# A change to a kernel

A Trainium2 kernel in Tile. Each change is traced through the code before it is run; then its result is given, and at the end why.

## The inputs

From the reference program:

~~~python
kernel_name = 'mk_seq_postln_d2_jaxref_r8_07a1cf'
~~~

The reference program's inputs, by name, type and shape:

~~~text
L0_attn_x: float32 [2, 1024, 128]
L0_attn_mask: bool [256, 256]
L0_attn_Wq: float32 [128, 128]
L0_attn_Wk: float32 [128, 128]
L0_attn_Wv: float32 [128, 128]
L0_attn_Wout: float32 [128, 128]
L0_ffn_wqkv: float32 [2, 128, 1536]
L0_ffn_q_scale: float32 [2, 64]
L0_ffn_k_scale: float32 [2, 64]
L0_ffn_wo: float32 [2, 512, 128]
L0_ffn_ln_g: float32 [2, 128]
L0_ffn_ln_b: float32 [2, 128]
L0_ffn_w1: float32 [2, 128, 682]
L0_ffn_b1: float32 [2, 682]
L0_ffn_w2: float32 [2, 341, 128]
L0_ffn_b2: float32 [2, 128]
L1_attn_Wq: float32 [2, 128, 128]
L1_attn_Wk: float32 [128, 128]
L1_attn_Wv: float32 [128, 128]
L1_attn_Wo: float32 [128, 256]
L1_ffn_gate_w: float32 [128, 8]
L1_ffn_fc_w: float32 [8, 128, 512]
L1_ffn_proj_w: float32 [8, 512, 128]
~~~

## The kernel

This version passes the check below. Parts that the changes do not touch are left out, as marked.

~~~python
from contextlib import ExitStack
import concourse.bass as bass
import concourse.tile as tile
from concourse import mybir
from concourse._compat import with_exitstack
F32 = mybir.dt.float32
AF = mybir.ActivationFunctionType
ALU = mybir.AluOpType
AX = mybir.AxisListType
P = 128
B = 2
T = 1024
D = 128
NBLK = 2
NT = 4
# ... lines 16 to 24 stand in the diff
    blocks = [(b, hf) for hf in range(NBLK) for b in range(B)]
    cp = ctx.enter_context(tc.tile_pool(name="const", bufs=1))
    xp = ctx.enter_context(tc.tile_pool(name="x", bufs=3))
    sp = ctx.enter_context(tc.tile_pool(name="small", bufs=3))
    psum = {}
    def big(name):
        return psum["b"].tile([P, 1024], F32, tag="big", name=name)
    def acc_bank(name):
        return psum["1"].tile([P, 512], F32, tag="acc", name=name)
    def one_bank(name):
        return psum["1"].tile([P, 512], F32, tag="one", name=name)
    cst = cp.tile([P, C_ALL], F32, name="cst")
    nc.sync.dma_start(cst[:, :C_BAND], a["cst"][:, :C_BAND])
    x = {}
    for b, hf in blocks:
        x[b, hf] = xp.tile([P, NT, D], F32, tag=f"x{b}{hf}", name=f"x0_{b}{hf}")
    for hf in range(NBLK):
        nc.sync.dma_start(
            x[0, hf], a["x"][0, hf * 512 : (hf + 1) * 512].rearrange("(t p) d -> p t d", p=P)
        )
    wa = cp.tile([P, 4, D], F32, name="wa")
    for n, w in enumerate(("Wq", "Wk", "Wv", "Wout")):
        nc.scalar.dma_start(wa[:, n, :], a[w])
    for hf in range(NBLK):
        nc.sync.dma_start(
            x[1, hf], a["x"][1, hf * 512 : (hf + 1) * 512].rearrange("(t p) d -> p t d", p=P)
        )
    nc.sync.dma_start(cst[:, C_BAND:], a["cst"][:, C_BAND:])
# ... lines 53 to 69 stand in the diff
        for i in range(n):
# ... lines 71 to 82 stand in the diff
            return psm.tile([P, 1024], F32, tag="mm", bufs=2, name=name)
        def exp_tile(name):
            return psm.tile([P, 512], F32, tag="ee", bufs=3, name=name)
        def acc_tile(name):
            return psm.tile([P, 512], F32, tag="aa", bufs=1, name=name)
        wpad = pool.tile([P, 2, 4, 4, 32], F32, name="wpad")
        nc.gpsimd.memset(wpad, 0.0)
        for n in range(2):
            nc.gpsimd.tensor_copy(
                wpad[:, n, :, :, 0:8].rearrange("p g h d -> p (g h) d"),
                wa[:, n, :].rearrange("p (h d) -> p h d", d=8),
            )
        nms = []
        for n in range(2):
            nm = pool.tile([P, 4, 4, 32], F32, name=f"nm{n}")
            nc.gpsimd.memset(nm, 0.0)
            nms.append(nm)
        vps = []
        for b in range(B):
            vp = pool.tile([P, 8, 16, 32], F32, name=f"vp{b}")
            nc.gpsimd.memset(vp, 1.0)
            vps.append(vp)
        xTs, zs, qks = {}, {}, {}
        def prepare_batch(b):
# ... lines 107 to 109 left out
            nc.scalar.copy(xT[:, :512], ps[:, :512])
            nc.vector.tensor_copy(xT[:, 512:], ps[:, 512:])
            xTs[b] = xT
            zs[b] = pool2.tile([P, 8, D], F32, tag="z", name=f"z{b}")
# ... lines 114 to 125 left out
        def project(u):
            b, g = divmod(u, 4)
            qT = pool2.tile([P, T], F32, tag="qT", name=f"qT{u}", bufs=3)
            kT = pool2.tile([P, T], F32, tag="kT", name=f"kT{u}", bufs=3)
            qks[u] = (qT, kT)
            for hf in range(2):
                for n, o in enumerate((qT, kT)):
                    part = o[:, hf * 512 : (hf + 1) * 512]
                    ps = exp_tile("ps_qk")
                    nc.tensor.matmul(
                        ps, wpad[:, n, g].rearrange("p h d -> p (h d)"),
                        xTs[b][:, hf * 512 : (hf + 1) * 512], start=True, stop=True,
                    )
                    if n == 0:
                        nc.scalar.activation(part, ps, AF.Copy, scale=8.0 ** -0.5)
                    else:
                        nc.scalar.activation(part, ps, AF.Identity, bias=onerow)
                    yield
        mxs = {}
        def max_matmuls(m, h):
            qT, kT = qks[m // 2]
# ... lines 147 to 150 left out
            for j in range(2):
                r = 32 * (2 * pair + j)
                nc.tensor.matmul(
                    s[:, j * 512 : (j + 1) * 512],
                    qT[r : r + 32, qt * P : (qt + 1) * P],
                    kT[r : r + 32, kh * 512 : (kh + 1) * 512],
# ... lines 157 to 168 left out
        def max_shift(m):
            qT, _ = qks[m // 2]
# ... lines 171 to 175 left out
        def exp_matmuls(m, h):
            qT, kT = qks[m // 2]
# ... lines 178 to 181 left out
            for j in range(2):
                head = 2 * (1 - pair) + j
# ... lines 184 to 196 left out
        def values_matmuls(m, kt):
# ... lines 198 to 206 left out
            if kt == 7:
                av = pool2.tile([P, 512], F32, tag="av", name="av")
                nc.scalar.copy(av, accs.pop(m))
                avs[m] = av
        avs = {}
        def values_divide(m):
            b, g = divmod(m // 2, 4)
            qh = m % 2
            av = avs.pop(m)
            ps = acc_tile("ps_av")
            transpose_tiles(ps, lambda i: av[:, i * P : (i + 1) * P], 4)
            psv = ps.rearrange("p (t h d) -> p t h d", t=4, h=4)
            rd = sp.tile([P, 4, 4], F32, tag="rd", name="rd")
            nc.vector.reciprocal(rd, psv[:, :, :, 8])
            nc.vector.tensor_mul(
# ... lines 222 to 224 left out
                psv[:, :, :, 0:8],
                rd.unsqueeze(3).to_broadcast([P, 4, 4, 8]),
            )
        def finish_batch(b):
# ... lines 229 to 231 left out
            nc.scalar.copy(zT[:, :512], ps[:, :512])
# ... lines 233 to 239 left out
            for hf in range(NBLK):
                y = xp.tile([P, NT, D], F32, tag="y", bufs=2, name=f"y{b}{hf}")
                nc.vector.scalar_tensor_tensor(
                    y.rearrange("p t d -> p (t d)"),
                    x[b, hf].rearrange("p t d -> p (t d)"), 2.0,
                    ps[:, hf * 512 : (hf + 1) * 512], ALU.mult, ALU.add,
                )
                xn = xp.tile([P, NT, D], F32, tag=f"x{b}{hf}", name=f"x1_{b}{hf}")
                layernorm(xn, y, NT)
                x[b, hf] = xn
        also = {}
        def at(step, f, *args):
            also.setdefault(step, []).append((f, args))
        UNITS, LATE = 16, 16 + AHEAD
        for m in range(UNITS):
            if m % 8 == 0 and m:
                at(16 * m - 14, prepare_batch, m // 8)
                at(16 * m - 4, prepare_values, m // 8)
            if m % 2 == 0 and m:
                parts = []
                for k in range(4):
                    at(16 * m - 10 + 2 * k, lambda parts=parts, u=m // 2: next(
                        parts[0] if parts else parts.append(project(u)) or parts[0], None))
            at(16 * m + 16, max_row, m)
            at(16 * m + 18, max_shift, m)
            for kt in range(8):
                at(LATE + 16 * m + 2 * kt + 5, values_matmuls, m, kt)
            at(LATE + 16 * m + 20, values_divide, m)
            if m % 8 == 7:
                at(LATE + 16 * m + 22, finish_batch, m // 8)
        prepare_batch(0)
        for _ in project(0):
            pass
        prepare_values(0)
        for t in range(LATE + 16 * UNITS + 24):
# ... lines 275 to 277 left out
            ss = exp_matmuls(me, he) if 0 <= me < UNITS else None
            if s is not None:
                max_reduce(m, h, s)
            if ss is not None:
                exp_apply(me, he, ss)
            for f, args in also.pop(t, ()):
                f(*args)
        assert not also
    HID = 341
    CH = [(0, 128), (128, 128), (256, 85)]
    def load_local(pool, layer):
        w = {}
        for name, shape in (
# ... lines 291 to 297 stand in the diff
            nc.sync.dma_start(w["sc"][:, 0, n, :], row.to_broadcast([P, 64]))
            nc.sync.dma_start(w["sc"][:, 1, n, 0:32], row[:, 32:64].to_broadcast([P, 32]))
            nc.sync.dma_start(w["sc"][:, 1, n, 32:64], row[:, 0:32].to_broadcast([P, 32]))
        nc.sync.dma_start(w["wo"], a["wo"][layer].rearrange("(c p) d -> p c d", p=P))
        nc.sync.dma_start(w["w1"], a["w1"][layer])
        for c, (c0, m) in enumerate(CH):
            nc.sync.dma_start(w["w2"][:m, c, :], a["w2"][layer, c0 : c0 + m, :])
            for n in range(2):
                nc.sync.dma_start(
                    w["b1"][:m, n, c : c + 1],
                    a["b1"][layer, n * HID + c0 : n * HID + c0 + m].unsqueeze(1),
                )
        nc.sync.dma_start(w["b2"], a["b2"][layer : layer + 1, :].to_broadcast([P, D]))
# ... lines 311 to 512 stand in the diff
        for b, hf in blocks:
            xb = x[b, hf]
            ps = one_bank("ps_xTc")
            transpose_tiles(ps, lambda i: xb[:, i, :], NT)
            xT = pool2.tile([P, 512], F32, tag="xTc", name="xTc")
            nc.scalar.copy(xT, ps)
            y = xp.tile([P, NT, D], F32, tag="y", bufs=2, name=f"yc{b}{hf}")
            for i in range(NT):
                t = hf * NT + i
                ps = big("ps_qkv")
                nc.tensor.matmul(
                    ps[:, :512], xT[:, i * P : (i + 1) * P], wc, start=True, stop=True
                )
                nc.scalar.copy(vs[b][:, t, :], ps[:, 384:512])
                q4 = ps[:, :384].rearrange("p (n s d) -> p n s d", n=3, s=2)
                t1 = pool2.tile([P, 3, 2, 64], F32, tag="t1c", name="t1c")
                t2 = pool2.tile([P, 3, 2, 64], F32, tag="t2c", name="t2c")
                nc.vector.tensor_mul(
                    t1.rearrange("p n s d -> p (n s) d"),
                    q4.rearrange("p n s d -> p (n s) d"),
                    cs[:, t, 0, :].unsqueeze(1).to_broadcast([P, 6, 64]),
                )
                nc.vector.tensor_mul(
                    t2.rearrange("p n s d -> p (n s) d"),
                    q4.rearrange("p n s d -> p (n s) d"),
                    cs[:, t, 1, :].unsqueeze(1).to_broadcast([P, 6, 64]),
                )
                rot = pool2.tile([P, 3, 2, 64], F32, tag="rotc", name="rotc")
                nc.gpsimd.tensor_sub(rot[:, :, 0, :], t1[:, :, 0, :], t2[:, :, 1, :])
                nc.gpsimd.tensor_add(rot[:, :, 1, :], t1[:, :, 1, :], t2[:, :, 0, :])
                ps = one_bank("ps_rotc")
                transpose_tiles(ps, lambda n: rot[:, n].rearrange("p s d -> p (s d)"), 3)
                qT = pool2.tile([P, 2, P], F32, tag="qTc", name="qTc")
                nc.scalar.activation(
                    qT.rearrange("p n q -> p (n q)"), ps[:, :256], AF.Copy, scale=float(D) ** -0.5
                )
                nc.vector.tensor_copy(kTs[b][:, t * P : (t + 1) * P], ps[:, 256:384])
                n_k = (t + 1) * P
                pc = pool2.tile([P, 2, T], F32, tag="pc", name="pc")
                sums = sp.tile([P, 2], F32, tag="sumc", name="sumc")
                nmx = sp.tile([P, 2], F32, tag="nmxc", name="nmxc")
                for n in range(2):
                    ps = big("ps_sc")
                    for k0 in range(0, n_k, 512):
                        k1 = min(k0 + 512, n_k)
                        nc.tensor.matmul(
                            ps[:, k0:k1], qT[:, n, :], kTs[b][:, k0:k1], start=True, stop=True
                        )
                    nc.vector.tensor_add(ps[:, n_k - P : n_k], ps[:, n_k - P : n_k], causal)
                    nc.vector.tensor_reduce(
                        nmx[:, n : n + 1], ps[:, :n_k], AX.X, ALU.max, negate=True
                    )
                    nc.scalar.activation(
                        pc[:, n, :n_k], ps[:, :n_k], AF.Exp,
                        bias=nmx[:, n : n + 1], accum_out=sums[:, n : n + 1],
                    )
                nc.vector.reciprocal(sums, sums)
                pT = pool2.tile([P, 8, 2, P], F32, tag="pTc", name="pTc")
                for k0 in range(0, t + 1, 4):
                    k1 = min(k0 + 4, t + 1)
                    ps = big("ps_pTc")
# ... lines 574 to 578 left out
                    copy = nc.scalar.copy if k0 else nc.vector.tensor_copy
                    copy(
                        pT[:, k0:k1].rearrange("p k n q -> p (k n q)"), ps[:, : 256 * (k1 - k0)]
                    )
                ot = acc_bank("ps_oc")
                for kt in range(t + 1):
                    nc.tensor.matmul(
                        ot[:, :256], vs[b][:, kt, :], pT[:, kt].rearrange("p n q -> p (n q)"),
                        start=(kt == 0), stop=(kt == t),
                    )
                oT = pool2.tile([P, 2, P], F32, tag="oTc", name="oTc")
                nc.scalar.copy(oT.rearrange("p n q -> p (n q)"), ot[:, :256])
                ps = one_bank("ps_woc")
                for n in range(2):
                    nc.tensor.matmul(
                        ps[:, n * P : (n + 1) * P], oT[:, n, :], woc[:, n, :],
# ... lines 595 to 605 left out
    def experts(pool2, gate, fc, proj):
        for b, hf in blocks:
            xb = x[b, hf]
# ... lines 609 to 611 left out
            nc.scalar.copy(xT, ps)
            ps = one_bank("ps_gate")
# ... lines 614 to 619 left out
            rev = revidx.unsqueeze(1).to_broadcast([P, NT, 8])
            def wide(v):
                return v.unsqueeze(2).to_broadcast([P, NT, 8])
            def tile8(tag):
                return sp.tile([P, NT, 8], F32, tag=tag, name=tag)
            def tile1(tag):
                return sp.tile([P, NT], F32, tag=tag, name=tag)
            mx = tile1("g_mx")
            nc.vector.reduce_max(mx, lg, axis=AX.X)
            ex = tile8("g_ex")
            nc.vector.tensor_sub(ex, lg, wide(mx))
            nc.scalar.activation(ex, ex, AF.Exp)
            def best(n):
                m = tile1(f"g_m{n}")
                nc.vector.reduce_max(m, ex, axis=AX.X)
# ... lines 635 to 637 left out
                at = tile1(f"g_at{n}")
                nc.vector.reduce_max(at, oh, axis=AX.X)
                nc.vector.tensor_tensor(oh, oh, wide(at), ALU.is_equal)
# ... lines 641 to 648 left out
            nc.vector.reciprocal(m1, m1)
            nc.vector.tensor_mul(won1, won1, wide(m1))
            ps = one_bank("ps_gT")
# ... lines 652 to 654 left out
            nc.scalar.copy(wT, ps[:8, :])
            oT = acc_bank("ps_moe")
            for e in range(8):
                psw = one_bank("ps_we")
                nc.tensor.matmul(
                    psw, cst[:8, C_SEL + e * P : C_SEL + (e + 1) * P], wT, start=True, stop=True
# ... lines 661 to 663 left out
                for f2 in range(2):
                    ps = big("ps_fc")
# ... lines 666 to 671 left out
                    g = pool2.tile([P, 2, 512], F32, tag="gm", name="gm", bufs=3)
                    nc.scalar.activation(g.rearrange("p f n -> p (f n)"), ps, AF.Gelu)
                    nc.vector.tensor_mul(g, g, we.unsqueeze(1).to_broadcast([P, 2, 512]))
                    for f in range(2):
                        first, last = e + f2 + f == 0, e == 7 and f2 + f == 2
                        nc.tensor.matmul(
                            oT, proj[:, e, 2 * f2 + f, :], g[:, f, :], start=first, stop=last
                        )
            oS = pool2.tile([P, 512], F32, tag="oS", name="oS")
            nc.scalar.copy(oS, oT)
            ps = one_bank("ps_om")
            transpose_tiles(ps, lambda i: oS[:, i * P : (i + 1) * P], NT)
            y = xp.tile([P, NT, D], F32, tag="y", bufs=2, name=f"ym{b}{hf}")
            nc.vector.tensor_add(y, ps.rearrange("p (t d) -> p t d", d=D), xb)
            xn = xp.tile([P, NT, D], F32, tag=f"x{b}{hf}", name=f"x4_{b}{hf}")
            layernorm(xn, y, NT)
            x[b, hf] = xn
    def store():
        for b, hf in blocks:
            nc.sync.dma_start(
# ... lines 692 to 698 stand in the diff
    nc.sync.dma_start(wc, a["wc"])
    cs = wl.tile([P, 8, 2, 64], F32, name="cs")
    nc.sync.dma_start(cs, a["cs"].rearrange("(t p) s d -> p t s d", p=P))
    woc = wl.tile([P, 2, D], F32, name="woc")
# ... lines 703 to 708 stand in the diff
        tc.tile_pool(name="psm", bufs=1, space=bass.MemoryType.PSUM) as psm,
# ... lines 710 to 719 stand in the diff
    for e in range(8):
        nc.sync.dma_start(fc[:, e, :], a["fc_w"][e])
        nc.sync.dma_start(proj[:, e], a["proj_w"][e].rearrange("(c p) d -> p c d", p=P))
    with tc.tile_pool(name="c1", bufs=1) as p1, tc.tile_pool(name="c2", bufs=2) as p2:
        second_attention(p1, p2, wc, woc, cs)
    with tc.tile_pool(name="m2", bufs=2) as p2:
        experts(p2, gate, fc, proj)
    store()
def _constants():
    import numpy as np
    f = np.float32
    cst = np.zeros((P, C_ALL), f)
    i = np.arange(P)
# ... lines 733 to 742 stand in the diff
    for e in range(8):
        cst[e, C_SEL + e * P : C_SEL + (e + 1) * P] = 1.0
    t = np.arange(T, dtype=f)
    half = np.arange(0, 64, 2, dtype=f)
    freqs = t[:, None] * (f(1.0) / f(10000.0) ** (half / f(64)))[None]
    base = (half + f(0.4 * 64)) / f(1.4 * 64)
    scale = base[None] ** ((t - f(T // 2)) / f(32))[:, None]
    cos, sin = np.cos(freqs), np.sin(freqs)
    tab = np.zeros((T, 2, 2, 64), f)
    for n, s in enumerate((scale * f(8.0), f(1.0) / scale)):
        tab[:, 0, n, :32] = tab[:, 0, n, 32:] = cos * s
        tab[:, 1, n, 32:] = sin * s
        tab[:, 1, n, :32] = -sin * s
    pos = np.arange(0, D, 2, dtype=f)
    ang = t[:, None] * (f(10000.0) ** (f(-2.0) * pos / f(D)))[None]
    cs = np.stack([np.cos(ang), np.sin(ang)], axis=1).astype(f)
    return {"cst": cst, "tab": tab, "cs": cs}
_PLAIN = {
    "x": "L0_attn_x", "Wq": "L0_attn_Wq", "Wk": "L0_attn_Wk", "Wv": "L0_attn_Wv", "Wout": "L0_attn_Wout",
    "wqkv": "L0_ffn_wqkv", "q_scale": "L0_ffn_q_scale", "k_scale": "L0_ffn_k_scale", "wo": "L0_ffn_wo",
    "ln_g": "L0_ffn_ln_g", "ln_b": "L0_ffn_ln_b", "w1": "L0_ffn_w1", "b1": "L0_ffn_b1",
    "w2": "L0_ffn_w2", "b2": "L0_ffn_b2",
    "gate_w": "L1_ffn_gate_w", "fc_w": "L1_ffn_fc_w", "proj_w": "L1_ffn_proj_w",
}
def kernel(**inputs):
    import numpy as np
    import concourse.bacc as bacc
    from concourse.bass_utils import run_bass_kernel_spmd
    data = {k: np.asarray(inputs[name]) for k, name in _PLAIN.items()}
    even_odd = np.concatenate([np.arange(0, D, 2), np.arange(1, D, 2)])
    wq, wk = np.asarray(inputs["L1_attn_Wq"]), np.asarray(inputs["L1_attn_Wk"])
    data["wc"] = np.concatenate(
        [wq[0].T[:, even_odd], wq[1].T[:, even_odd], wk.T[:, even_odd], np.asarray(inputs["L1_attn_Wv"]).T],
        axis=1,
    )
    data["woc"] = np.asarray(inputs["L1_attn_Wo"]).T
# ... lines 779 to 781 left out
    for k, v in data.items():
        v = np.ascontiguousarray(v)
        arrays[f"in_{k}"] = v
        aps[k] = nc.dram_tensor(f"in_{k}", v.shape, mybir.dt.from_np(v.dtype), kind="ExternalInput").ap()
    out = nc.dram_tensor("out", (B, T, D), F32, kind="ExternalOutput").ap()
# ... lines 787 to 790 left out
~~~

## The check

Each version is built for the chip and then run in the instruction-level simulator with its race detector on. The run must end, and the outputs must be finite and agree with the reference within bounds. A version can fail by a data race, a semaphore race, a deadlock, NaN or inf, wrong values, a read of memory that it has not written, or a refusal by the build. The simulator fills memory that was never written with NaN and refuses most reads of bytes that still belong to an earlier tile. Tile gives a tile its slot at its first write; tiles of one tag take their slots in the order in which the code first writes them, while other ready work may be reordered; a deadlock over slots is found when the kernel is built.

## Change 1, to the kernel above

~~~diff
--- before.py
+++ after.py
@@ -16,9 +16,9 @@
 EPS = 1e-5
 MASKED = -1.0e30
 C_ID, C_SH, C_CARRY, C_BAND, C_BAND0, C_CAUSAL, C_REV, C_ONE, C_SEL = (
-    0, 128, 256, 384, 576, 768, 896, 904, 905,
+    0, 128, 256, 384, 512, 640, 768, 776, 777,
 )
-C_ALL = 905 + 8 * 128
+C_ALL = 777 + 8 * 128
 @with_exitstack
 def transformer_kernel(ctx: ExitStack, tc: tile.TileContext, a, out):
     nc = tc.nc
@@ -53,17 +53,17 @@
     ident = cst[:, C_ID : C_ID + P]
     shift = cst[:, C_SH : C_SH + P]
     carry = cst[:, C_CARRY : C_CARRY + P]
-    band = cst[:, C_BAND : C_BAND + 192]
-    band0 = cst[:, C_BAND0 : C_BAND0 + 192]
+    band = cst[:, C_BAND : C_BAND + P]
+    band0 = cst[:, C_BAND0 : C_BAND0 + P]
     causal = cst[:, C_CAUSAL : C_CAUSAL + P]
     revidx = cst[:, C_REV : C_REV + 8]
     onerow = cst[:, C_ONE : C_ONE + 1]
-    eps = cp.tile([P, 1], F32, name="eps")
-    nc.vector.memset(eps, EPS)
+    neghalf = cp.tile([P, 1], F32, name="neghalf")
+    nc.vector.memset(neghalf, -0.5)
     def transpose_tiles(ps, src, n):
         for i in range(n):
             nc.tensor.transpose(ps[:, i * P : (i + 1) * P], src(i), ident)
-    def layernorm(o, y, n):
+    def norm_factors(y, n):
         st = sp.tile([P, n, 6], F32, tag="ln_st", name="ln_st")
         mv = sp.tile([P, n, 2], F32, tag="ln_mv", name="ln_mv")
         rs = sp.tile([P, n], F32, tag="ln_rs", name="ln_rs")
@@ -71,12 +71,17 @@
             nc.vector.bn_stats(st[:, i, :], y[:, i, :])
         for i in range(n):
             nc.vector.bn_aggr(mv[:, i, :], st[:, i, :])
-        nc.scalar.activation(rs, mv[:, :, 1], AF.Sqrt, bias=eps)
-        nc.vector.reciprocal(rs, rs)
+        nc.gpsimd.tensor_scalar_add(rs, mv[:, :, 1], EPS)
+        nc.gpsimd.tensor_tensor(rs, rs, neghalf.to_broadcast([P, n]), ALU.pow)
+        return mv, rs
+    def norm_apply(o, y, factors, n):
+        mv, rs = factors
         for i in range(n):
             nc.vector.tensor_scalar(
                 o[:, i, :], y[:, i, :], mv[:, i, 0:1], rs[:, i : i + 1], ALU.subtract, ALU.mult
             )
+    def layernorm(o, y, n):
+        norm_apply(o, y, norm_factors(y, n), n)
     AHEAD = 6
     def first_attention(pool, pool2, psm):
         def max_tile(name):
@@ -291,7 +296,7 @@
             ("wqkv", [P, 1536]), ("wo", [P, 4, D]), ("w1", [P, 2 * HID]), ("w2", [P, 3, D]),
             ("b1", [P, 2, 3]), ("b2", [P, D]), ("lng", [P, 1]), ("lnb", [P, 1]), ("sc", [P, 2, 2, 64]),
         ):
-            w[name] = pool.tile(shape, F32, tag=name, name=f"{name}_{layer}")
+            w[name] = pool.tile(shape, F32, tag=f"{name}{layer}", name=f"{name}_{layer}")
         nc.sync.dma_start(w["wqkv"], a["wqkv"][layer])
         for n, s in enumerate(("q_scale", "k_scale")):
             row = a[s][layer : layer + 1, :]
@@ -311,202 +316,303 @@
         nc.sync.dma_start(w["lng"], a["ln_g"][layer].unsqueeze(1))
         nc.sync.dma_start(w["lnb"], a["ln_b"][layer].unsqueeze(1))
         return w
-    def local_layers(pool, pool2, wpool, w, tab):
-        pms = []
-        for n in range(2):
-            pm = pool.tile([P, 8, 256], F32, name=f"pm{n}")
-            nc.gpsimd.memset(pm, 0.0)
-            pms.append(pm)
+    def local_layers(pool, pool2, psl, ws, tab):
+        def double(name):
+            return psl.tile([P, 1024], F32, tag="d", bufs=3, name=name)
+        def single(name):
+            return psl.tile([P, 512], F32, tag="s", bufs=2, name=name)
         x_in = dict(x)
+        tabls = []
         for layer in range(2):
-            if layer:
-                w = load_local(wpool, layer)
-            tabl = pool2.tile([P, 8, 2, 2, 64], F32, tag="tabl", name=f"tabl{layer}", bufs=1)
+            tabl = tab if layer else pool.tile([P, 8, 2, 2, 64], F32, name="tabl0")
             nc.gpsimd.tensor_mul(
                 tabl.rearrange("p t a b d -> p t (a b d)"),
                 tab.rearrange("p t a b d -> p t (a b d)"),
-                w["sc"].rearrange("p a b d -> p (a b d)").unsqueeze(1).to_broadcast([P, 8, 256]),
-            )
-            hTs, kTs, vs, x1s = {}, {}, {}, {}
-            for b, hf in blocks:
-                local_block(pool2, w, tabl, pms, b, hf, hTs, kTs, vs, x1s)
-        for b, hf in blocks:
+                ws[layer]["sc"].rearrange("p a b d -> p (a b d)").unsqueeze(1).to_broadcast([P, 8, 256]),
+            )
+            tabls.append(tabl)
+        vbufs, vhbufs = [], []
+        for n in range(5):
+            v = pool.tile([P, 8, 65], F32, name=f"vb{n}")
+            nc.gpsimd.memset(v[:, :, 64:65], 1.0)
+            vbufs.append(v)
+        for n in range(5):
+            vhbufs.append(pool.tile([P, 8, 65], F32, name=f"vh{n}"))
+        N = 32
+        tiles = [(layer, b, t) for layer in range(2) for t in range(8) for b in range(B)]
+        hTs, x1s, lasts, st = {}, {}, {}, [{} for _ in range(N)]
+        def head(layer, b, hf):
+            xb = x[b, hf]
+            hT = pool2.tile([P, 513], F32, tag="hT", name="hT", bufs=4)
+            ps = single("ps_hT")
+            transpose_tiles(ps, lambda i: xb[:, i, :], NT)
+            nc.scalar.copy(hT[0:64, 0:512], ps[0:64, :])
+            nc.vector.tensor_copy(hT[64:128, 1:513], ps[64:128, :])
+            if hf == 0:
+                nc.gpsimd.memset(hT[64:128, 0:1], 0.0)
+            else:
+                nc.gpsimd.tensor_copy(hT[64:128, 0:1], hTs[layer, b, 0][64:128, 512:513])
+            hTs[layer, b, hf] = hT
+            x1s[layer, b, hf] = xp.tile([P, NT, D], F32, tag=f"x{b}{hf}", name=f"xl_{b}{hf}")
+        ffs = {}
+        def ff_shift(layer, b, hf):
+            x1 = x1s[layer, b, hf]
+            sh = single("ps_sh")[:, :256].rearrange("p (t d) -> p t d", d=64)
+            nc.tensor.matmul(sh, shift, x1[:, :, 64:128], start=True, stop=False)
+            nc.tensor.matmul(sh[:, 1:4, :], carry, x1[:, 0:3, 64:128], start=False, stop=(hf == 0))
+            if hf:
+                nc.tensor.matmul(
+                    sh[:, 0, :], carry, lasts[layer, b], start=False, stop=True
+                )
+            else:
+                lasts[layer, b] = pool2.tile([P, 64], F32, tag="last", name="last", bufs=4)
+                nc.gpsimd.tensor_copy(lasts[layer, b], x1[:, 3, 64:128])
+            h = pool2.tile([P, NT, D], F32, tag="h", name="h")
+            nc.gpsimd.tensor_copy(h[:, :, 0:64], x1[:, :, 0:64])
+            nc.vector.tensor_copy(h[:, :, 64:128], sh)
+            ffs[layer, b, hf] = {"h": h, "ln": norm_factors(h, NT)}
+        def ff_norm(layer, b, hf):
+            f, w = ffs[layer, b, hf], ws[layer]
+            norm_apply(f["h"], f["h"], f["ln"], NT)
+            ps = single("ps_hn")
+            transpose_tiles(ps, lambda i: f["h"][:, i, :], NT)
+            hnT = pool2.tile([P, 512], F32, tag="hnT", name="hnT")
+            nc.scalar.activation(hnT, ps, AF.Identity, scale=w["lng"], bias=w["lnb"])
+            xb2 = pool2.tile([P, NT, D], F32, tag="xb2", name="xb2", bufs=2)
+            nc.gpsimd.tensor_add(xb2, x1s[layer, b, hf], w["b2"].unsqueeze(1).to_broadcast([P, NT, D]))
+            f["hnT"], f["xb2"], f["mts"] = hnT, xb2, []
+        def ff_in(layer, b, hf, c):
+            f, w = ffs[layer, b, hf], ws[layer]
+            c0, m = CH[c]
+            ps = double("ps_w1")
+            for n in range(2):
+                nc.tensor.matmul(
+                    ps[:m, n * 512 : (n + 1) * 512],
+                    w["w1"][:, n * HID + c0 : n * HID + c0 + m], f["hnT"], start=True, stop=True,
+                )
+            gl = pool2.tile([P, 512], F32, tag="gl", name="gl", bufs=1)
+            nc.scalar.activation(gl[:m], ps[:m, 512:], AF.Gelu, bias=w["b1"][:m, 1, c : c + 1])
+            mt = pool2.tile([P, 512], F32, tag=f"mt{c}", name=f"mt{c}", bufs=1)
+            nc.vector.scalar_tensor_tensor(
+                mt[:m], ps[:m, :512], w["b1"][:m, 0, c : c + 1], gl[:m], ALU.add, ALU.mult
+            )
+            f["mts"].append(mt)
+        def ff_out(layer, b, hf):
+            f, w = ffs.pop((layer, b, hf)), ws[layer]
+            ps = single("ps_w2")
+            for i in range(NT):
+                for c, (c0, m) in enumerate(CH):
+                    nc.tensor.matmul(
+                        ps[:, i * P : (i + 1) * P], f["mts"][c][:m, i * P : (i + 1) * P],
+                        w["w2"][:m, c, :], start=(c == 0), stop=(c == 2),
+                    )
+            x2 = xp.tile([P, NT, D], F32, tag=f"x{b}{hf}", name=f"xf_{b}{hf}")
+            nc.vector.tensor_add(x2, ps.rearrange("p (t d) -> p t d", d=D), f["xb2"])
+            x[b, hf] = x2
+        def last_norm(b, hf):
             y = xp.tile([P, NT, D], F32, tag="y", bufs=2, name=f"yl{b}{hf}")
             nc.gpsimd.tensor_add(y, x[b, hf], x_in[b, hf])
             xn = xp.tile([P, NT, D], F32, tag=f"x{b}{hf}", name=f"x2_{b}{hf}")
             layernorm(xn, y, NT)
             x[b, hf] = xn
-    def local_block(pool2, w, tabl, pms, b, hf, hTs, kTs, vs, x1s):
-        xb = x[b, hf]
-        hT = pool2.tile([P, 513], F32, tag="hT", name="hT", bufs=4)
-        ps = one_bank("ps_hT")
-        transpose_tiles(ps, lambda i: xb[:, i, :], NT)
-        nc.scalar.copy(hT[0:64, 0:512], ps[0:64, :])
-        nc.vector.tensor_copy(hT[64:128, 1:513], ps[64:128, :])
-        if hf == 0:
-            nc.gpsimd.memset(hT[64:128, 0:1], 0.0)
-        else:
-            nc.gpsimd.tensor_copy(hT[64:128, 0:1], hTs[b][64:128, 512:513])
-        hTs[b] = hT
-        ss = sp.tile([P, NT, 16], F32, tag="ss", name="ss")
-        raws = []
-        for i in range(NT):
-            hTi = hT[:, i * P : (i + 1) * P]
-            ps = big("ps_qk2")
-            for n in range(2):
-                nc.tensor.matmul(
-                    ps[:, n * 512 : (n + 1) * 512], hTi, w["wqkv"][:, n * 512 : (n + 1) * 512],
+        def project(n):
+            layer, b, t = tiles[n]
+            s, w = st[n], ws[layer]
+            s["hT"] = hTs[layer, b, t // NT][:, t % NT * P : (t % NT + 1) * P]
+            ps = double("ps_qk2")
+            for k in (1, 0):
+                nc.tensor.matmul(
+                    ps[:, k * 512 : (k + 1) * 512], s["hT"], w["wqkv"][:, k * 512 : (k + 1) * 512],
                     start=True, stop=True,
                 )
-            raw = pool2.tile([P, 1024], F32, tag="raw", name="raw", bufs=6)
-            nc.scalar.copy(raw, ps)
-            sq = pool2.tile([P, 1024], F32, tag="t2", name="sq")
-            nc.gpsimd.tensor_mul(sq, raw, raw)
-            nc.vector.reduce_sum(ss[:, i, :], sq.rearrange("p (h d) -> p h d", d=64), axis=AX.X)
-            raws.append(raw)
-        rn = sp.tile([P, NT, 16], F32, tag="rn", name="rn")
-        nc.scalar.activation(rn, ss, AF.Sqrt)
-        nc.vector.tensor_scalar_max(rn, rn, 1e-12)
-        nc.vector.reciprocal(rn, rn)
-        x1 = xp.tile([P, NT, D], F32, tag=f"x{b}{hf}", name=f"xl_{b}{hf}")
-        for i in range(NT):
-            t = hf * NT + i
-            raw = raws[i]
-            raw3 = raw.rearrange("p (h d) -> p h d", d=64)
-            nc.vector.tensor_mul(raw3, raw3, rn[:, i, :].unsqueeze(2).to_broadcast([P, 16, 64]))
-            raw4 = raw.rearrange("p (n h d) -> p n h d", n=2, d=64)
-            t2 = pool2.tile([P, 2, 8, 64], F32, tag="t2", name="t2")
+            s["raw"] = pool2.tile([P, 1024], F32, tag="raw", name="raw", bufs=2)
+            s["t1"] = pool2.tile([P, 2, 8, 64], F32, tag="t1", name="t1", bufs=3)
+            for k in (1, 0):
+                nc.scalar.copy(s["raw"][:, k * 512 : (k + 1) * 512], ps[:, k * 512 : (k + 1) * 512])
+            for k in (1, 0):
+                nc.vector.tensor_mul(
+                    s["t1"][:, k], ps[:, k * 512 : (k + 1) * 512].rearrange("p (h d) -> p h d", d=64),
+                    tabls[layer][:, t, 0, k, :].unsqueeze(1).to_broadcast([P, 8, 64]),
+                )
+            s["sq"] = pool2.tile([P, 1024], F32, tag="sq", name="sq", bufs=1)
+            nc.scalar.activation(s["sq"], s["raw"], AF.Square)
+            s["t2"] = pool2.tile([P, 2, 8, 64], F32, tag="t2", name="t2", bufs=2)
+            raw4 = s["raw"].rearrange("p (n h d) -> p n h d", n=2, d=64)
             for lo, hi in ((0, 32), (32, 0)):
                 nc.gpsimd.tensor_mul(
-                    t2[:, :, :, lo : lo + 32],
+                    s["t2"][:, :, :, lo : lo + 32],
                     raw4[:, :, :, hi : hi + 32],
-                    tabl[:, t, 1, :, lo : lo + 32].unsqueeze(2).to_broadcast([P, 2, 8, 32]),
-                )
-            t1 = pool2.tile([P, 2, 8, 64], F32, tag="t1", name="t1")
-            nc.vector.tensor_mul(
-                t1, raw4, tabl[:, t, 0, :, :].unsqueeze(2).to_broadcast([P, 2, 8, 64])
-            )
-            rot = t1.rearrange("p n h d -> p (n h d)")
-            nc.vector.tensor_add(rot, rot, t2.rearrange("p n h d -> p (n h d)"))
-            ps = big("ps_rot")
-            transpose_tiles(ps, lambda j: rot[:, j * P : (j + 1) * P], 8)
-            qT = pool2.tile([P, 4, P], F32, tag="qT2", name="qT2")
-            nc.scalar.copy(qT.rearrange("p c q -> p (c q)"), ps[:, :512])
-            kT = pool2.tile([P, 4, 192], F32, tag="kT2", name="kT2", bufs=4)
-            nc.vector.tensor_copy(
-                kT[:, :, 64:192], ps[:, 512:].rearrange("p (c k) -> p c k", c=4)
-            )
-            if t == 0:
+                    tabls[layer][:, t, 1, :, lo : lo + 32].unsqueeze(2).to_broadcast([P, 2, 8, 32]),
+                )
+        def project_v(n):
+            layer, b, t = tiles[n]
+            s = st[n]
+            ps = single("ps_v2")
+            nc.tensor.matmul(ps, s["hT"], ws[layer]["wqkv"][:, 1024:1536], start=True, stop=True)
+            s["v"], s["vh"] = vbufs[n % 5], vhbufs[n % 5]
+            s["v_ps"] = ps
+        def keep_v(n):
+            layer, b, t = tiles[n]
+            s = st[n]
+            nc.scalar.copy(s["v"][:, :, 0:64], s.pop("v_ps").rearrange("p (h d) -> p h d", d=64))
+            if t:
+                nc.sync.dma_start(s["vh"][0:64], st[n - 2]["v"][64:128])
+            else:
+                nc.gpsimd.memset(s["vh"][0:64], 0.0)
+            nc.sync.dma_start(s["vh"][64:128], s["v"][0:64])
+        def rotate(n):
+            s = st[n]
+            rn = s["rn"] = pool2.tile([P, 16], F32, tag="rn", name="rn", bufs=4)
+            nc.vector.reduce_sum(rn, s.pop("sq").rearrange("p (h d) -> p h d", d=64), axis=AX.X)
+            nc.gpsimd.tensor_scalar_max(rn, rn, 1e-24)
+            nc.gpsimd.tensor_tensor(rn, rn, neghalf.to_broadcast([P, 16]), ALU.pow)
+        def rotate_sum(n):
+            s = st[n]
+            rot = s["rot"] = s["t1"].rearrange("p n h d -> p (n h d)")
+            nc.vector.tensor_add(rot, rot, s.pop("t2").rearrange("p n h d -> p (n h d)"))
+        def scale_k(n):
+            s = st[n]
+            k = s["t1"][:, 1]
+            nc.gpsimd.tensor_mul(k, k, s["rn"][:, 8:16].unsqueeze(2).to_broadcast([P, 8, 64]))
+        def transpose_qk(n):
+            layer, b, t = tiles[n]
+            s = st[n]
+            ps = double("ps_rot")
+            transpose_tiles(ps, lambda j: s["rot"][:, j * P : (j + 1) * P], 8)
+            s["qT"] = pool2.tile([P, 4, P], F32, tag="qT2", name="qT2", bufs=1)
+            kT = s["kT"] = pool2.tile([P, 4, 192], F32, tag="kT2", name="kT2", bufs=4)
+            nc.scalar.copy(kT[:, :, 64:192], ps[:, 512:].rearrange("p (c k) -> p c k", c=4))
+            nc.scalar.copy(s["qT"].rearrange("p c q -> p (c q)"), ps[:, :512])
+            if t:
+                nc.gpsimd.tensor_copy(kT[:, :, 0:64], st[n - 2]["kT"][:, :, 128:192])
+            else:
                 nc.gpsimd.memset(kT[:, :, 0:64], 0.0)
-            else:
-                nc.gpsimd.tensor_copy(kT[:, :, 0:64], kTs[b][:, :, 128:192])
-            kTs[b] = kT
-            pm = pms[t % 2]
-            for q4 in range(2):
-                ps = big("ps_sim")
-                psv = ps.rearrange("p (n k) -> p n k", k=256)
-                for pl in range(2):
+        def scores(n):
+            layer, b, t = tiles[n]
+            s = st[n]
+            ps = double("ps_sim")
+            psv = ps.rearrange("p (r c k) -> p r c k", r=2, k=P)
+            for c in range(4):
+                for win in range(2):
                     for r in range(2):
                         nc.tensor.matmul(
-                            psv[:, r * 2 + pl, 0:192],
-                            qT[64 * r : 64 * r + 64, 2 * q4 + pl, :],
-                            kT[64 * r : 64 * r + 64, 2 * q4 + pl, :],
+                            psv[64 * win : 64 * win + 64, r, c, :],
+                            s["qT"][64 * r : 64 * r + 64, c, 64 * win : 64 * win + 64],
+                            s["kT"][64 * r : 64 * r + 64, c, 64 * win : 64 * win + P],
                             start=True, stop=True,
                         )
+            pm = s["pm"] = pool2.tile([P, 8, P], F32, tag="pm", name="pm", bufs=2)
+            for r in range(2):
                 nc.vector.tensor_add(
-                    pm[:, q4 * 4 : q4 * 4 + 4, 64:256],
-                    psv[:, :, 0:192],
-                    (band0 if t == 0 else band).unsqueeze(1).to_broadcast([P, 4, 192]),
-                )
-            nmx = sp.tile([P, 8], F32, tag="nmx", name="nmx")
-            nc.vector.tensor_reduce(nmx, pm[:, :, 64:256], AX.X, ALU.max, negate=True)
-            sums = sp.tile([P, 8], F32, tag="sums", name="sums")
-            for n in range(8):
+                    pm[:, 4 * r : 4 * r + 4, :], psv[:, r],
+                    (band0 if t == 0 else band).unsqueeze(1).to_broadcast([P, 4, P]),
+                )
+            nb = s["nb"] = pool2.tile([P, 8], F32, tag="nb", name="nb", bufs=2)
+            nc.vector.tensor_reduce(nb, pm, AX.X, ALU.max)
+            nb3 = nb.rearrange("p (r c) -> p r c", r=2)
+            nc.vector.scalar_tensor_tensor(
+                nb3, nb3, -1.0, s["rn"][:, 0:8].rearrange("p (c r) -> p r c", r=2), ALU.mult, ALU.mult
+            )
+        def exps(n):
+            s = st[n]
+            for k in range(8):
+                head = 2 * (k % 4) + k // 4
                 nc.scalar.activation(
-                    pm[:, n, 64:256], pm[:, n, 64:256], AF.Exp,
-                    bias=nmx[:, n : n + 1], accum_out=sums[:, n : n + 1],
-                )
-            nc.vector.reciprocal(sums, sums)
-            nc.gpsimd.tensor_mul(
-                pm[:, :, 64:256], pm[:, :, 64:256], sums.unsqueeze(2).to_broadcast([P, 8, 192])
-            )
-            ps = one_bank("ps_v2")
-            nc.tensor.matmul(ps, hT[:, i * P : (i + 1) * P], w["wqkv"][:, 1024:1536], start=True, stop=True)
-            v = pool2.tile([P, 512], F32, tag="v", name="v", bufs=5)
-            nc.vector.tensor_copy(v, ps)
-            vs[b, t] = v
-            pts = []
-            for own in range(2) if t else (1,):
-                ps = big("ps_pT")
-                transpose_tiles(ps, lambda n: pm[:, n, own * P : (own + 1) * P], 8)
-                pT = pool2.tile([P, 8, P], F32, tag=f"pT{own}", name=f"pT{own}")
-                pf = pT.rearrange("p n q -> p (n q)")
-                nc.scalar.copy(pf[:, :512], ps[:, :512])
-                nc.vector.tensor_copy(pf[:, 512:], ps[:, 512:])
-                pts.append((pT, vs[b, t - 1 + own]))
-            ot = acc_bank("ps_o").rearrange("p (c q) -> p c q", c=4)
-            for n in range(8):
-                q4, r, pl = n // 4, n // 2 % 2, n % 2
-                c = 2 * q4 + pl
-                head = 2 * c + r
-                for m, (pT, v) in enumerate(pts):
-                    nc.tensor.matmul(
-                        ot[64 * r : 64 * r + 64, c, :],
-                        v[:, head * 64 : (head + 1) * 64],
-                        pT[:, n, :],
-                        start=(m == 0), stop=(m == len(pts) - 1),
-                    )
-            oT = pool2.tile([P, 4, P], F32, tag="oT", name="oT")
-            nc.scalar.copy(oT, ot)
-            ps = one_bank("ps_wo")
+                    s["pm"][:, k, :], s["pm"][:, k, :], AF.Exp,
+                    scale=s["rn"][:, head : head + 1], bias=s["nb"][:, k : k + 1],
+                )
+        def transpose_p(n):
+            s = st[n]
+            ps = double("ps_pT")
+            transpose_tiles(ps, lambda k: s["pm"][:, k, :], 8)
+            pT = s["pT"] = pool2.tile([P, 8, P], F32, tag="pT", name="pT", bufs=1)
+            nc.scalar.copy(pT.rearrange("p n q -> p (n q)"), ps)
+        def outputs(n):
+            s = st[n]
+            ps = s["po"] = double("ps_o")
+            for r in range(2):
+                for c in range(4):
+                    for win in range(2):
+                        nc.tensor.matmul(
+                            ps[64 * win : 64 * win + 64, r * 512 + c * 65 : r * 512 + (c + 1) * 65],
+                            s["pT"][:, 4 * r + c, 64 * win : 64 * win + 64],
+                            s["v" if win else "vh"][:, 2 * c + r, :],
+                            start=True, stop=True,
+                        )
+        def divide(n):
+            s = st[n]
+            po = s.pop("po").rearrange("p (r x) -> p r x", r=2)[:, :, :260].rearrange(
+                "p r (c d) -> p r c d", d=65
+            )
+            rs = sp.tile([P, 2, 4], F32, tag="rs", name="rs", bufs=4)
+            nc.vector.reciprocal(rs, po[:, :, :, 64])
+            o = s["o"] = pool2.tile([P, 4, 2, 64], F32, tag="o", name="o", bufs=2)
+            nc.vector.tensor_mul(
+                o.rearrange("p c r d -> p r c d"), po[:, :, :, 0:64],
+                rs.unsqueeze(3).to_broadcast([P, 2, 4, 64]),
+            )
+        def transpose_o(n):
+            s = st[n]
+            ps = single("ps_oT")
+            transpose_tiles(ps, lambda c: s["o"][:, c].rearrange("p r d -> p (r d)"), 4)
+            oT = s["oT"] = pool2.tile([P, 4, P], F32, tag="oT", name="oT", bufs=1)
+            nc.scalar.copy(oT.rearrange("p c q -> p (c q)"), ps)
+        def add_out(n):
+            layer, b, t = tiles[n]
+            s = st[n]
+            ps = single("ps_wo")
             for c in range(4):
                 nc.tensor.matmul(
-                    ps[:, :D], oT[:, c, :], w["wo"][:, c, :], start=(c == 0), stop=(c == 3)
-                )
-            nc.vector.tensor_add(x1[:, i, :], ps[:, :D], xb[:, i, :])
-        x1s[b, hf] = x1
-        sh = one_bank("ps_sh")[:, :256].rearrange("p (t d) -> p t d", d=64)
-        nc.tensor.matmul(sh, shift, x1[:, :, 64:128], start=True, stop=False)
-        nc.tensor.matmul(sh[:, 1:4, :], carry, x1[:, 0:3, 64:128], start=False, stop=(hf == 0))
-        if hf:
-            nc.tensor.matmul(
-                sh[:, 0, :], carry, x1s[b, hf - 1][:, 3, 64:128], start=False, stop=True
-            )
-        h = pool2.tile([P, NT, D], F32, tag="h", name="h")
-        nc.gpsimd.tensor_copy(h[:, :, 0:64], x1[:, :, 0:64])
-        nc.vector.tensor_copy(h[:, :, 64:128], sh)
-        layernorm(h, h, NT)
-        ps = one_bank("ps_hn")
-        transpose_tiles(ps, lambda i: h[:, i, :], NT)
-        hnT = pool2.tile([P, 512], F32, tag="hnT", name="hnT", bufs=1)
-        nc.vector.tensor_scalar(hnT, ps, w["lng"], w["lnb"], ALU.mult, ALU.add)
-        xb2 = pool2.tile([P, NT, D], F32, tag="xb2", name="xb2", bufs=1)
-        nc.gpsimd.tensor_add(xb2, x1, w["b2"].unsqueeze(1).to_broadcast([P, NT, D]))
-        mts = []
-        for c, (c0, m) in enumerate(CH):
-            ps = big("ps_w1")
-            for n in range(2):
-                nc.tensor.matmul(
-                    ps[:m, n * 512 : (n + 1) * 512],
-                    w["w1"][:, n * HID + c0 : n * HID + c0 + m], hnT, start=True, stop=True,
-                )
-            gl = pool2.tile([P, 512], F32, tag="gl", name="gl")
-            nc.scalar.activation(gl[:m], ps[:m, 512:], AF.Gelu, bias=w["b1"][:m, 1, c : c + 1])
-            mt = pool2.tile([P, 512], F32, tag=f"mt{c}", name=f"mt{c}", bufs=1)
-            nc.vector.scalar_tensor_tensor(
-                mt[:m], ps[:m, :512], w["b1"][:m, 0, c : c + 1], gl[:m], ALU.add, ALU.mult
-            )
-            mts.append(mt)
-        ps = one_bank("ps_w2")
-        for i in range(NT):
-            for c, (c0, m) in enumerate(CH):
-                nc.tensor.matmul(
-                    ps[:, i * P : (i + 1) * P], mts[c][:m, i * P : (i + 1) * P], w["w2"][:m, c, :],
-                    start=(c == 0), stop=(c == 2),
-                )
-        x2 = xp.tile([P, NT, D], F32, tag=f"x{b}{hf}", name=f"xf_{b}{hf}")
-        nc.vector.tensor_add(x2, ps.rearrange("p (t d) -> p t d", d=D), xb2)
-        x[b, hf] = x2
+                    ps[:, :D], s["oT"][:, c, :], ws[layer]["wo"][:, c, :], start=(c == 0), stop=(c == 3)
+                )
+            s["wo_ps"] = ps
+        def add_x(n):
+            layer, b, t = tiles[n]
+            nc.vector.tensor_add(
+                x1s[layer, b, t // NT][:, t % NT, :], st[n].pop("wo_ps")[:, :D],
+                x[b, t // NT][:, t % NT, :],
+            )
+        more = {}
+        def at(step, f, *args):
+            more.setdefault(step, []).append((f, args))
+        for layer in range(2):
+            for hf in range(2):
+                for b in range(B):
+                    last = 16 * layer + 8 * hf + 6 + b
+                    at(last + 5, ff_shift, layer, b, hf)
+                    at(last + 6, ff_norm, layer, b, hf)
+                    for c in range(3):
+                        at(last + 7, ff_in, layer, b, hf, c)
+                    at(last + 8, ff_out, layer, b, hf)
+                    if layer == 0:
+                        at(last + 9, head, 1, b, hf)
+                    else:
+                        at(last + 9, last_norm, b, hf)
+        for hf in range(NBLK):
+            for b in range(B):
+                head(0, b, hf)
+        def run(f, n):
+            if 0 <= n < N:
+                f(n)
+        for step in range(N + 9):
+            run(scale_k, step - 1)
+            run(transpose_qk, step - 2)
+            run(transpose_p, step - 3)
+            run(project, step)
+            run(scores, step - 2)
+            run(transpose_o, step - 4)
+            run(outputs, step - 3)
+            run(exps, step - 2)
+            run(rotate, step)
+            run(project_v, step)
+            run(divide, step - 3)
+            run(add_out, step - 4)
+            run(rotate_sum, step)
+            run(add_x, step - 4)
+            run(keep_v, step)
+            for f, args in more.pop(step, ()):
+                f(*args)
+        assert not more
     def second_attention(pool, pool2, wc, woc, cs):
         kTs = {b: pool.tile([P, T], F32, name=f"kTc{b}") for b in range(B)}
         vs = {b: pool.tile([P, 8, D], F32, name=f"vc{b}") for b in range(B)}
@@ -692,7 +798,7 @@
                 out[b, hf * 512 : (hf + 1) * 512].rearrange("(t p) d -> p t d", p=P), x[b, hf]
             )
     wl = ctx.enter_context(tc.tile_pool(name="wl", bufs=1))
-    w0 = load_local(wl, 0)
+    ws = [load_local(wl, 0)]
     tab = wl.tile([P, 8, 2, 2, 64], F32, name="tab")
     nc.sync.dma_start(tab, a["tab"].rearrange("(t p) a b d -> p t a b d", p=P))
     wc = wl.tile([P, 512], F32, name="wc")
@@ -703,6 +809,7 @@
     nc.sync.dma_start(woc, a["woc"].rearrange("(n p) d -> p n d", p=P))
     gate = wl.tile([P, 8], F32, name="gate")
     nc.sync.dma_start(gate, a["gate_w"])
+    ws.append(load_local(wl, 1))
     ordered = {mybir.EngineType.PE, mybir.EngineType.Activation, mybir.EngineType.DVE}
     with (
         tc.tile_pool(name="a1", bufs=1) as p1, tc.tile_pool(name="a2", bufs=2) as p2,
@@ -710,10 +817,14 @@
         tc.manual_schedule(engines=ordered),
     ):
         first_attention(p1, p2, psm)
+    with (
+        tc.tile_pool(name="l1", bufs=1) as p1, tc.tile_pool(name="l2", bufs=1) as p2,
+        tc.tile_pool(name="psl", bufs=1, space=bass.MemoryType.PSUM) as psl,
+        tc.manual_schedule(engines=ordered | {mybir.EngineType.Pool}),
+    ):
+        local_layers(p1, p2, psl, ws, tab)
     psum["b"] = ctx.enter_context(tc.tile_pool(name="psb", bufs=3, space=bass.MemoryType.PSUM))
     psum["1"] = ctx.enter_context(tc.tile_pool(name="ps1", bufs=1, space=bass.MemoryType.PSUM))
-    with tc.tile_pool(name="l1", bufs=1) as p1, tc.tile_pool(name="l2", bufs=2) as p2:
-        local_layers(p1, p2, wl, w0, tab)
     we = ctx.enter_context(tc.tile_pool(name="we", bufs=1))
     fc = we.tile([P, 8, 512], F32, name="fc")
     proj = we.tile([P, 8, 4, D], F32, name="proj")
@@ -733,10 +844,12 @@
     cst[:, C_ID : C_ID + P] = np.eye(P, dtype=f)
     cst[i[:-1], C_SH + i[1:]] = 1.0
     cst[P - 1, C_CARRY] = 1.0
-    c = np.arange(192)
-    in_band = (c[None] >= i[:, None]) & (c[None] <= i[:, None] + 64)
-    cst[:, C_BAND : C_BAND + 192] = np.where(in_band, f(0), f(MASKED))
-    cst[:, C_BAND0 : C_BAND0 + 192] = np.where(in_band & (c[None] >= 64), f(0), f(MASKED))
+    c, q = np.arange(P), i % 64
+    in_band = (c[None] >= q[:, None]) & (c[None] <= q[:, None] + 64)
+    cst[:, C_BAND : C_BAND + P] = np.where(in_band, f(0), f(MASKED))
+    cst[:, C_BAND0 : C_BAND0 + P] = np.where(
+        in_band & ((c[None] >= 64) | (i[:, None] >= 64)), f(0), f(MASKED)
+    )
     cst[:, C_CAUSAL : C_CAUSAL + P] = np.where(i[None] <= i[:, None], f(0), f(MASKED))
     cst[:, C_REV : C_REV + 8] = 8 - np.arange(8)
     cst[:, C_ONE] = i % 32 == 8
~~~

### Trace

**1. Hunks in order.**
- Constants: `C_BAND`/`C_BAND0` shrink to 128 columns, `C_ALL` is 777+1024.
- `eps` becomes `neghalf`; `layernorm` splits into `norm_factors` (Pool add and pow into tag `ln_rs`) and `norm_apply`.
- `load_local` tags carry the layer, and both layers load into `wl`.
- `local_layers` becomes a 32-tile, 41-step software pipeline. PSUM pool `psl` has tags `d` (3 slots of 2 banks) and `s` (2 slots of 1 bank). SBUF tags are `t1`, `raw`, `kT2`, `pm`, `hT` and others; `vb0..4` and `vh0..4` are fixed buffers.
- The call site opens `psl` under `manual_schedule` with PE, Activation, DVE and Pool ordered, before `psb`/`ps1`.
- `_constants`: the masks are per 64-row window.

**2. Constants.** Offsets 384+128=512, +128=640, +128=768, +8=776, +1=777 agree with the slices. For window 0 the keys are `kT` columns 0..127; column c is token c-64, and `c >= q`, `c <= q+64` is the old band at i=q. For window 1 the old column is c+64 and i=q+64, so the same inequality results. `band0` masks c<64 only in rows below 64, where the previous tile is absent. The masks agree.

**3. Norm.** Is `neghalf` written before use? `nc.vector.memset(neghalf, -0.5)` precedes every call. (var+EPS)^-0.5 equals the old reciprocal of sqrt. max(ss,1e-24)^-0.5 equals 1/max(sqrt(ss),1e-12). All operands are SBUF fp32, so the PSUM ban on GpSimd is not met. Whether the builder takes `ALU.pow` there, the Trainium skill does not say; it stays a residual risk.

**4. PSUM totals.** `psl`: 3×2+2×1=8 banks, opened after `psm` closes. `psb`/`ps1` open after `psl` closes: 3×2 plus tags `acc` and `one` = 8. Exactly full each time.

**5. Slots of `d`.** With ordered engines, can a fourth tile wait on a reader placed later? In one step the writers are `transpose_qk`, `transpose_p`, `project`, `scores`, `outputs`, then `ff_in`. All but `outputs` have their readers in the same function. `ps_o` is read in `divide`, after `exps`, `rotate`, `project_v`, none of which takes a `d`. No cycle.

**6. Slots of `s`.** `ps_oT` is drained at once. `project_v` opens `ps_v2`, then `add_out` opens `ps_wo`: two live. `add_x` drains `ps_wo` and `keep_v` drains `ps_v2` before any function in `more` takes a third.

**7. SBUF rotation, middle trip step 10.** `scale_k(9)` and `transpose_qk(8)` read `t1` of 9 and 8; `project(10)` writes a third: bufs=3 suffices. `transpose_p(7)` reads `pm` 7 before `scores(8)` writes. `kT(8)` copies from `kT(6)`; 6, 7, 8 are live of four. `qT2`, `pT`, `oT`, `sq` have one buffer each, and each is read within its step. `rn(8)` is written at step 8 and last read by `exps` at step 10; the four slots cover it.

**8. One-buffer feed-forward tags.** `h` has one buffer. For layer 0, hf 0, last is 6 and 7. At step 12 the list is `ff_norm(b0)`, then `ff_shift(b1)`, because b0 registered first; `h` is read by the transposes before its rewrite. At step 13, `ff_in(b0)` three times precedes `ff_norm(b1)`, so `hnT` is free. At step 14, `ff_out(b0)` precedes `ff_in(b1)`, so `mt0..2` are free. `xb2` overlaps by two and has two buffers.

**9. Layer hand-over.** `head(1,0,0)` runs at the end of step 15 and tile 16 projects at step 16. `head(1,1,0)` at 16 precedes tile 17; the hf 1 heads at 23 and 24 precede tiles 24 and 25. The last entry is 31+9=40, and `range(41)` reaches it, so `assert not more` holds. `hT` has four slots; the fifth takes that of (0,0,0), last projected at step 6.

**10. Tag `x{b}{hf}`, three slots.** First writes: x0, x1 (kept as `x_in`), xl, xf, xl, xf, x2. xf of layer 0 takes x0's slot. xl of layer 1 takes the old xl, whose last reader is the `xb2` add. xf of layer 1 takes xf of layer 0, whose last reader is `add_x`. x2 takes xl of layer 1. No wait points forward. `add_x` of tile 6 runs at step 10, before `ff_shift` at 11.

**11. Values.** Is the ones column of `vh` ever unwritten? The DMAs copy all 65 columns, from `v[64:128]` of tile n-2 and `v[0:64]` of n, and `memset(v[:, :, 64:65], 1.0)` filled column 64. For t=0, tiles 0, 1, 16, 17, rows 0..63 are zeroed whole, matching the mask. Buffer n%5 is rewritten at step n+5; its readers, `outputs(n)` at n+3 and the DMAs at n and n+2, come earlier in the code and Tile tracks them.

**12. Matmul placement.** `scores` contracts 64 rows at partition 64r, so two row tiles can run together. The Trainium skill's PSUM page forbids different row tiles in one bank at once. `psv` puts r at stride 512 fp32, so r=0 stays in the first bank and r=1 in the second. `win` alters only the column tile, which may share a bank. `outputs` contracts all 128 rows; 4×65=260 columns fit a bank. Each group there is a single `start=True` matmul, so cleared bits harm nothing. In `ff_shift` the first matmul covers all 256 columns before the additions.

**13. Arithmetic.** Row k=4r+c is head 2c+r in `exps`, in the `"p (c r) -> p r c"` view, and in `outputs`. `nb` is -max·rn with rn positive, so exp(rn·s - rn·max) is at most 1. Keys are scaled by `rn[:, 8:16]` before the transpose. Normalising after rotation is linear. `o` is written as c, r, d, matching `wo`'s rows. `tabl0` is computed from `tab` before layer 1 scales it in place.

**14. Space.** In the local phase, per partition in bytes: const 9,312, `x`/`y` 28,672, `wl` 43,616, `l1` 28,992, `l2` 91,584, in all 202,176 plus a few KB of `small`, against about 212,992. It fits by more than 5 KiB. The first attention's total cannot be formed, since lines are left out; the second layer's weights in `wl` add about 14,000 bytes there.

**15. Weighing.** No fault was found. The riskiest new access is the shifted value buffer `vh`, closed by the two DMAs in `keep_v` with the five-way rotation; next are the row tiles, closed by `r=2` leading the `psv` view. What remains is the pow on Pool and unseen SBUF space in the first attention. The forecast is a pass.

Verdict before the run: it passes the check (chance of passing: 80 in 100).

### Result

The version passed the check. It also gave the right result on a Trainium2 chip.

## Why change 1 passed

A near version deadlocked:

~~~text
DeadlockException: Deadlock detected!
Tile xb2_5493 (needed by I-5494, InstTensorTensor from kernel.py::382) is waiting for a slot of tag 'xb2' (without tag= or offset=, a tile's tag is its name) of pool 'l2' (bufs=1); all of that tag's slots are held by xb2_5323.
If the tiles on a line above must be live at the same time, raise bufs= for their tag or give some of them another tag.
  line 900, in kernel: with tile.TileContext(nc) as tc:
~~~

From that version to this one:

~~~diff
--- before.py
+++ after.py
@@ -379,5 +379,5 @@
             hnT = pool2.tile([P, 512], F32, tag="hnT", name="hnT")
             nc.scalar.activation(hnT, ps, AF.Identity, scale=w["lng"], bias=w["lnb"])
-            xb2 = pool2.tile([P, NT, D], F32, tag="xb2", name="xb2")
+            xb2 = pool2.tile([P, NT, D], F32, tag="xb2", name="xb2", bufs=2)
             nc.gpsimd.tensor_add(xb2, x1s[layer, b, hf], w["b2"].unsqueeze(1).to_broadcast([P, NT, D]))
             f["hnT"], f["xb2"], f["mts"] = hnT, xb2, []
~~~

The weakest place is the tag `xb2`, whose tile is written in `ff_norm` and not read until `ff_out`, two steps later. For layer 0, hf 0, `last` is 6 for b=0 and 7 for b=1. `ff_norm` therefore runs at steps 12 and 13, and `ff_out(b0)` only at 14. Two tiles are live from step 13, and `bufs=2` holds both. The next pair starts at step 20, after `ff_out(b1)` at 15.

The near version omits that argument, so the tag takes the bufs=1 of `l2`. Its message names I-5494, at the `nc.gpsimd.tensor_add(xb2, ...)` line, waiting while xb2_5323 holds the only slot. Likely the pair is b=1 waiting on b=0.

Pool is in the ordered set, so its step-14 copy into `kT[:, :, 0:64]` stays behind the stuck add. `scores` needs that copy. Its band additions on the Vector engine precede the `x2` addition in `ff_out` that would free the slot. That closes the cycle.

The deciding rule, from the message and the code: tiles live together under one tag need that many slots. The earlier kernel used `bufs=1` safely because `local_block` read `xb2` in the same call.

The trace in hindsight. The forecast was right. Step 8 decided it: "`xb2` overlaps by two and has two buffers", which recounts from steps 12, 13 and 14. The trace did not spell out what one slot would cause, namely the cycle through the ordered Pool queue. The result settles the doubt on `ALU.pow` with GpSimd in step 3 and the unseen SBUF space of the first attention in step 14; both build, and the chip run was right. The space part of step 14 rested on left-out lines for the first attention only; the local sum of 202,176 bytes recounts.

To carry over. When a serial block is split into functions run at staggered steps on ordered engines, count for each tag how many tiles are written before the first one's last read, and compare with its `bufs`.
